# A change to a kernel

A Trainium2 kernel in raw Bass. Each change is traced through the code before it is run; then its result is given, and at the end why.

## The inputs

From the reference program:

~~~python
kernel_name = 'mk_hybrid_d1_jaxref_r4_46b8cd'
~~~

The reference program's inputs, by name, type and shape:

~~~text
L0_attn_a_hidden_states: float32 [8, 1024, 256]
L0_attn_a_alpha: float32 [1, 1, 256]
L0_attn_a_fc_w: float32 [256, 256]
L0_attn_a_fc_b: float32 [256]
L0_attn_a_fc_r_w: float32 [256, 256]
L0_attn_a_fc_r_b: float32 [256]
L0_attn_a_fc_i_w: float32 [256, 256]
L0_attn_a_fc_i_b: float32 [256]
L0_attn_a_fc_gate_w: float32 [256, 256]
L0_attn_a_fc_gate_b: float32 [256]
L0_attn_a_norm_w: float32 [256]
L0_attn_a_norm2_w: float32 [256]
L0_attn_a_mlp_gate_w: float32 [768, 256]
L0_attn_a_mlp_gate_b: float32 [768]
L0_attn_a_mlp_fc_w: float32 [768, 256]
L0_attn_a_mlp_fc_b: float32 [768]
L0_attn_a_out_w: float32 [256, 768]
L0_attn_a_out_b: float32 [256]
L0_attn_b_W_in: float32 [256, 1024]
L0_attn_b_conv_w: float32 [512, 4]
L0_attn_b_conv_b: float32 [512]
L0_attn_b_W_x: float32 [512, 48]
L0_attn_b_W_dt: float32 [16, 512]
L0_attn_b_b_dt: float32 [512]
L0_attn_b_A_log: float32 [512, 16]
L0_attn_b_D: float32 [512]
L0_attn_b_W_out: float32 [512, 256]
L0_ffn_norm_weight: float32 [256]
L0_ffn_router_weight: float32 [16, 256]
L0_ffn_router_bias: float32 [16]
L0_ffn_fc1_weight: float32 [16, 1024, 256]
L0_ffn_fc1_bias: float32 [16, 1024]
L0_ffn_fc2_weight: float32 [16, 256, 1024]
L0_ffn_fc2_bias: float32 [16, 256]
~~~

## The kernel

This version passes the check below. Parts that the changes do not touch are left out, as marked.

~~~python
from contextlib import ExitStack
import concourse.bass as bass
from concourse import mybir
F32 = mybir.dt.float32
BF16 = mybir.dt.bfloat16
F16 = mybir.dt.float16
U32 = mybir.dt.uint32
ALU = mybir.AluOpType
ACT = mybir.ActivationFunctionType
AX_X = mybir.AxisListType.X
P = 128
D = 256
KD = D // P
B, L = 8, 1024
T = B * L
CH = 512
NCH = T // CH
TB = CH // P
H3 = 3 * D
KM = H3 // P
E, F, CAP = 16, 1024, T // 16
KF = F // P
DI, NS, DTR, KC = 2 * D, 16, D // 16, 4
KI = DI // P
# ... lines 25 to 32 left out
    def wait(self, eng, sem, count, least=1):
# ... lines 34 to 39 left out
def recurrence_block(nc, x_in, x_out, w):
    x_rows = x_in.rearrange("(c t p) d -> c p t d", p=P, t=TB)
# ... lines 42 to 49 left out
    with ExitStack() as ctx:
        def sb(name, shape, dt=F32):
            return ctx.enter_context(nc.sbuf_tensor("a_" + name, shape, dt))
        def sem(name):
            return nc.alloc_semaphore("a_" + name)
        w_proj = sb("w_proj", [P, KD, 4, D])
        w_mlp = sb("w_mlp", [P, KD, 2, H3])
        w_out = sb("w_out", [P, KM, D])
        table = sb("table", [P, ncols])
        outb = sb("outb", [P, D])
        ident = sb("ident", [P, P])
        mean_w = sb("mean_w", [P, P])
        one = sb("one", [P, 1])
        eps6 = sb("eps6", [P, 1])
        sp = sb("sp", [P, 6, KD])
        xt = sb("xt", [P, 2, TB, D])
        u_rows = sb("u_rows", [P, TB, D])
        h_rows = sb("h_rows", [P, TB, D])
        xr = sb("xr", [P, TB, D])
# ... lines 69 to 76 left out
        u_cols = sb("u_cols", [P, 2, KD, CH])
# ... lines 78 to 80 left out
        decay = sb("decay", [P, KD, CH])
# ... lines 82 to 85 left out
        gate = sb("gate", [P, KD, CH])
# ... lines 87 to 94 left out
        RING = 4
        ring = ctx.enter_context(nc.psum_tensor("a_ring", [P, RING, CH], F32))
        ps_out = ctx.enter_context(nc.psum_tensor("a_ps_out", [P, 2, CH], F32))
        ps_tr = ctx.enter_context(nc.psum_tensor("a_ps_tr", [P, 2, CH], F32))
        table_in, proj_in, weights_in = sem("table_in"), sem("proj_in"), sem("weights_in")
        setup = sem("setup")
        alpha_abs, alpha_exp, alpha_ln = sem("alpha_abs"), sem("alpha_exp"), sem("alpha_ln")
        consts = sem("consts")
        ident0 = sem("ident0")
        x_loaded = [sem("x_loaded0"), sem("x_loaded1")]
# ... lines 105 to 107 left out
        stats_ready, std_ready, rows_ready = sem("stats_ready"), sem("std_ready"), sem("rows_ready")
# ... lines 109 to 120 left out
        NW = 4
# ... lines 122 to 449 left out
def experts_block(nc, tag, x_tab, rows_tab, share_tab, list_tab, w):
    NT = T // P
    NJ = P // E
    NQ = NT // NJ
    SPAN = NQ * P
    LO, HI = 32, CAP // 32
    DIG = 2 * HI
# ... lines 457 to 459 left out
    XB = 4
# ... lines 461 to 463 left out
    with ExitStack() as ctx:
        def sb(name, shape, dt=F32):
            return ctx.enter_context(nc.sbuf_tensor(tag + name, shape, dt))
        def sem(name):
            return nc.alloc_semaphore(tag + name)
        def ps(name, shape):
            return ctx.enter_context(nc.psum_tensor(tag + name, shape, F32))
        ident = sb("ident", [P, P])
# ... lines 472 to 494 left out
        before = sb("before", [P, P])
# ... lines 496 to 502 left out
        count = sb("count", [P, 1])
# ... lines 504 to 513 left out
        part = sb("part", [P, NT, E])
# ... lines 515 to 534 left out
        with ExitStack() as routing:
            xt = routing.enter_context(nc.sbuf_tensor(tag + "xt", [P, XB, TB, D], F32))
            xn = routing.enter_context(nc.sbuf_tensor(tag + "xn", [P, 2, TB, D], F32))
            xcols = routing.enter_context(nc.sbuf_tensor(tag + "xcols", [P, 2, KD, CH], F32))
        hot_lo = sb("hot_lo", [P, NT, MAXG, LO], BF16)
        hot_hi = sb("hot_hi", [P, NT, MAXG, HI], BF16)
        RING = 4
        ring = ps("ring", [P, RING, CH])
        ps_tr = ps("ps_tr", [P, 2, CH])
        ps_y = ps("ps_y", [P, 2, CH])
        weights_in, consts, ident0 = sem("weights_in"), sem("consts"), sem("ident0")
        x_loaded = [sem(f"x_loaded{n}") for n in range(XB)]
        rows_stored = [sem("rows_stored0"), sem("rows_stored1")]
        stats_steps, t_steps, passed = sem("stats_steps"), sem("t_steps"), sem("passed")
        stats_ready, std_ready, rows_ready = sem("stats_ready"), sem("std_ready"), sem("rows_ready")
        scale_ready, router_zero, warm_set = sem("scale_ready"), sem("router_zero"), sem("warm_set")
# ... lines 551 to 553 left out
        soft, exp_in, exp_done = sem("soft"), sem("exp_in"), sem("exp_done")
# ... lines 555 to 561 left out
        w_in = [sem("w_in0"), sem("w_in1")]
# ... lines 563 to 571 left out
        def experts(eng, stages, first=-2):
# ... lines 573 to 1032 left out
def state_space_block(nc, x_in, x_out, w):
    NH = B * L // CH
    STEPS = 2 * NS
    LAST = NH * STEPS
    RING = 7
    BANKS = 3
    BC = 2 * NS
    XD = 3 * BC + DTR
    PAD = KC - 1
    ADD_LAG = 3
    x_rows = x_in.rearrange("(c t p) d -> c p t d", p=P, t=TB)
# ... lines 1044 to 1050 stand in the diff
             6: (("b", 11, 0), ("project", 1, 1)), 7: (("b", 12, 1), ("convolve", 0, 0)), 8: (("c", 3, 1),),
             9: (("b", 13, 1), ("project", 2, 0)), 10: (("b", 14, 1), ("convolve", 1, 0)), 11: (("b", 15, 1),),
             12: (("c", 4, 1), ("project", 3, 0)), 13: (("convolve", 2, 1),), 15: (("convolve", 3, 0),),
             17: (("gate", 0, 1),), 18: (("gate", 1, 0),), 19: (("gate", 2, 1),), 20: (("xdbl", 0, 0),),
# ... lines 1055 to 1065 stand in the diff
            return 1 <= H <= NH
        if name == "back":
            return 1 <= H <= NH
        if name in ("b", "c") and s < NS:
            return 0 <= H < NH
# ... lines 1071 to 1081 left out
    for H in range(NH + 1):
# ... lines 1083 to 1087 left out
    def by_pool(m):
        return m % NS in BY_POOL
# ... lines 1090 to 1093 left out
    with ExitStack() as ctx:
        def sb(name, shape, dt=F32):
            return ctx.enter_context(nc.sbuf_tensor("b_" + name, shape, dt))
        def sem(name):
            return nc.alloc_semaphore("b_" + name)
        def ps(name, shape):
            return ctx.enter_context(nc.psum_tensor("b_" + name, shape, F32))
        w_in = sb("w_in", [P, KD, 2 * DI])
        w_x = sb("w_x", [P, KI, XD])
        w_dt = sb("w_dt", [P, DI])
        w_out = sb("w_out", [P, KI, D])
        taps = sb("taps", [P, KI, KC])
        tab = sb("tab", [P, 3, KI])
        a_log = sb("a_log", [P, KI, NS])
        ident = sb("ident", [P, P])
        diag_conv = sb("diag_conv", [P, KI, KC, P])
        pick_i = sb("pick_i", [P, BC], U32)
        pick_r = sb("pick_r", [P, 2], U32)
        pick_f = sb("pick_f", [P, BC])
        pick_rf = sb("pick_rf", [P, 1])
        pick = sb("pick", [P, BC], BF16)
        one = sb("one", [P, 1])
        eps = sb("eps", [P, 1])
        zeros = sb("zeros", [P, KI, PAD])
        xt = sb("xt", [P, TB, D])
        stats = sb("stats", [P, NH * TB, 6])
        mv = sb("mv", [P, NH * TB, 2])
        inv = sb("inv", [P, NH * TB])
        inv_sq = sb("inv_sq", [P, NH * TB])
        shift = sb("shift", [P, NH * TB])
        u_cols = sb("u_cols", [P, KD, CH])
        xin = sb("xin", [P, KI, PAD + CH])
        tail = sb("tail", [P, KI, PAD])
        soft = xin[:, :, 0:CH]
        xc = sb("xc", [P, 2, KI, CH])
        xc_d = sb("xc_d", [P, 2, CH])
        sres = sb("sres", [P, 2, TB, DI])
        xd = sb("xd", [P, CH])
        minus_mid = sb("minus_mid", [P, 3 * BC], BF16)
        minus_low = sb("minus_low", [P, 3 * BC], BF16)
        parts = sb("parts", [P, 2, CH], BF16)
        delta = sb("delta", [P, 2, KI, CH])
        du = sb("du", [P, 2, KI, CH])
        b_all = sb("b_all", [P, NS, CH])
        c_some = sb("c_some", [P, NP, CH])
        carry = sb("carry", [P, STEPS, 2])
        hc = sb("hc", [P, RING, 2, CH])
        yg = sb("yg", [P, TB, 2 * P])
        yg_cols = sb("yg_cols", [P, KI, CH])
        xr = sb("xr", [P, TB, D])
        yo = sb("yo", [P, TB, D])
        ps_y = ps("ps_y", [P, TB, 2 * P])
# ... lines 1146 to 1157 stand in the diff
        xc_ready, gates_ready, xc_d_ready = sem("xc_ready"), sem("gates_ready"), sem("xc_d_ready")
        high_ready, dt_ready, mid_left, mid_ready, low_left = sem("high_ready"), sem("dt_ready"), sem("mid_left"), sem("mid_ready"), sem("low_left")
        soft_exp, soft_ready = sem("soft_exp"), sem("soft_ready")
        delta_ready, du_ready = sem("delta_ready"), sem("du_ready")
        c_done = sem("c_done")
        a_ready, dbu_ready, scanned, carried = sem("a_ready"), sem("dbu_ready"), sem("scanned"), sem("carried")
# ... lines 1164 to 1171 stand in the diff
        def bank_of(G, name, k):
            return bank_no[G, name, k][0]
        def wait_filled(eng, G, name, k):
            b, n = bank_no[G, name, k]
            eng.wait_ge(side_done[b], n + 1)
        def wait_taken(eng, G, name, k):
            b, n = bank_no[G, name, k]
            eng.wait_ge(side_read[b], n + 1)
        block = ctx.enter_context(nc.Block())
# ... lines 1181 to 1198 stand in the diff
                    wait_filled(eng, G, "turn", 1)
                    eng.dma_start(xt[:, :, :], x_rows[G + 1]).then_inc(x_loaded, 16)
                if G < 2:
                    continue
                wait_filled(eng, G - 2, "out", TB - 1)
                if G - 1 < NH:
                    eng.dma_start(xr[:, :, :], x_rows[G - 1]).then_inc(xr_loaded, 16)
                for t in range(TB):
                    wait_taken(eng, G - 2, "out", t)
                eng.dma_start(y_rows[G - 2], yo[:, :, :]).then_inc(y_stored, 16)
            eng.wait_ge(y_stored, 16 * NH)
        @block.gpsimd
        def _(eng):
            eng.memset(ident[:, :], 0.0).then_inc(ident0, 1)
# ... lines 1213 to 1218 stand in the diff
            eng.iota(pick_r[:, 0:1], [[0, 1]], base=0, channel_multiplier=1).then_inc(consts, 1)
            eng.memset(zeros[:, :, :], 0.0).then_inc(consts, 1)
            eng.memset(minus_mid[:, :], 0.0).then_inc(consts, 1)
            eng.memset(minus_low[:, :], 0.0).then_inc(consts, 1)
            def softplus(G, i):
                par, pair = G % 2, slice(2 * i, 2 * i + 2)
                eng.wait_ge(soft_ready, G + 1)
                eng.tensor_tensor(delta[:, par, pair], delta[:, par, pair], soft[:, pair], ALU.add).then_inc(delta_ready, 1)
            def times_x(G, i):
# ... lines 1228 to 1238 stand in the diff
                if 0 <= u < LAST:
                    Hu, su = divmod(u, STEPS)
                    i, n = divmod(su, NS)
                    after(eng, added, u - RING + 1)
                    if i == 0:
                        wait_taken(eng, Hu, "b", n)
                    if n == 0:
                        eng.wait_ge(du_ready, 2 * Hu + i + 1)
# ... lines 1247 to 1249 left out
                if 0 <= u < LAST and by_pool(u):
                    k = BY_POOL.index(u % NS)
                    eng.wait_ge(scanned, 2 * u + 2)
                    if u % STEPS < NS:
                        wait_taken(eng, u // STEPS, "c", k)
                    if u // STEPS % 2 == 0:
                        eng.wait_ge(carried, STEPS * (u // STEPS // 2) + u % STEPS + 1)
# ... lines 1257 to 1262 stand in the diff
                    if s == 28:
                        softplus(H + 1, 0)
                    if s == 29:
                        times_x(H + 1, 0)
# ... lines 1267 to 1269 left out
        def _(eng):
            eng.preload_act_table_set("natural_log_exp_and_others")
            def read_out(G, name, k):
                par = G % 2
                b = bank_of(G, name, k)
                wait_filled(eng, G, name, k)
                src, done = side[:, b], side_read[b]
                if name == "turn":
                    eng.activation(u_cols[:, k], src, ACT.Copy).then_inc(done, 1)
                elif name == "project":
                    if k == 0:
                        after(eng, delta_ready, 2 * G)
                        if G % 2:
                            eng.wait_ge(tail_saved, G)
                        front = tail if G % 2 else zeros
                        eng.activation(xin[:, :, 0:PAD], front[:, :, :], ACT.Copy)
                    eng.activation(xin[:, k, PAD:PAD + CH], src, ACT.Copy).then_inc(done, 1)
# ... lines 1287 to 1300 stand in the diff
                elif name == "back":
                    eng.activation(yg_cols[:, k], src, ACT.Copy).then_inc(done, 1)
# ... lines 1303 to 1315 stand in the diff
                    wait_taken(eng, H, "gate", 3)
                    eng.activation(sres[:, H % 2], sres[:, H % 2], ACT.Silu).then_inc(gates_ready, 1)
                if H + 1 < NH:
                    wait_taken(eng, H + 1, "convolve", 3)
                    eng.activation(tail[:, :, :], xin[:, :, CH:CH + PAD], ACT.Copy).then_inc(tail_saved, 1)
                    eng.activation(xc[:, (H + 1) % 2], xc[:, (H + 1) % 2], ACT.Silu).then_inc(xc_ready, 1)
                eng.preload_act_table_set("natural_log_exp_and_others")
            def high(G):
                b = bank_of(G, "xdbl", 0)
                wait_filled(eng, G, "xdbl", 0)
                if G >= 1:
                    after(eng, c_done, dve_before[STEPS * (G - 1)])
                eng.activation(parts[0:3 * BC, G % 2], side[0:3 * BC, b], ACT.Copy).then_inc(high_ready, 1)
                eng.activation(xd[3 * BC:XD, :], side[3 * BC:XD, b], ACT.Copy).then_inc(dt_ready, 1)
            def middle(G):
                eng.wait_ge(mid_left, G + 1)
                eng.activation(parts[0:3 * BC, G % 2], side[0:3 * BC, bank_of(G, "xdbl", 0)], ACT.Copy).then_inc(mid_ready, 1)
            def low(G):
                b = bank_of(G, "xdbl", 0)
                eng.wait_ge(low_left, G + 1)
                eng.activation(parts[0:3 * BC, G % 2], side[0:3 * BC, b], ACT.Copy).then_inc(side_read[b], 1)
            def times_d(turn):
                G, i = divmod(turn, 2)
                eng.wait_ge(xc_ready, G + 1)
                if turn:
                    eng.wait_ge(added, NS * (turn - 1) + 1)
                for j in range(2):
                    c = 2 * i + j
# ... lines 1344 to 1355 stand in the diff
                eng.wait_ge(inv_ready, 3 * batch + 1)
                eng.activation(inv[:, of], inv[:, of], ACT.Exp, scale=-0.5).then_inc(inv_ready, 1)
# ... lines 1358 to 1366 stand in the diff
            def decay(q):
                m, j = divmod(q, 2)
                H, s = divmod(m, STEPS)
                i, n = divmod(s, NS)
                if n == 0 and j == 0:
                    eng.wait_ge(delta_ready, 2 * H + i + 1)
# ... lines 1373 to 1402 stand in the diff
                    Hf, sf = divmod(m - ago, STEPS)
                    for name, k in fills_of(Hf, sf):
                        if name != "xdbl" and PARTS.get(name, 1) == ago:
                            read_out(goal(Hf, name, k), name, k)
                if H < NH - 1:
                    if s == 22:
                        high(H + 1)
                    if s == 23:
                        middle(H + 1)
                    if s == 24:
                        low(H + 1)
# ... lines 1414 to 1419 stand in the diff
                    silus(H)
                if H < NH - 1:
                    if s == 22:
                        times_d(2 * H + 2)
# ... lines 1424 to 1430 left out
        def _(eng):
            eng.wait_ge(consts, 8)
            def bank_free(G, name, k):
                b, n = bank_no[G, name, k]
                after(eng, side_read[b], n)
# ... lines 1436 to 1443 stand in the diff
                    mm = eng.matmul(side[:, b], diag_conv[:, k, tap], xin[:, k, tap:tap + CH], start=tap == 0, stop=tap == KC - 1)
                if taps_now[-1] == KC - 1:
                    mm.then_inc(side_done[b], 1)
            def xdbl(G, kbs):
                b = bank_of(G, "xdbl", 0)
                if kbs[0] == 0:
                    eng.wait_ge(xc_ready, G + 1)
                    bank_free(G, "xdbl", 0)
                for kb in kbs:
                    mm = eng.matmul(side[0:XD, b], w_x[:, kb], xc[:, G % 2, kb], start=kb == 0, stop=kb == KI - 1,
                                    skip_group_check=True)
                if kbs[-1] == KI - 1:
                    mm.then_inc(side_done[b], 1)
            def take_off(G, minus, ready, left):
                eng.wait_ge(ready, G + 1)
                eng.matmul(side[0:3 * BC, bank_of(G, "xdbl", 0)], minus[0:3 * BC, :], parts[0:3 * BC, G % 2],
                           start=False, stop=True, skip_group_check=True).then_inc(left, 1)
            def fill(G, name, k):
# ... lines 1462 to 1466 left out
                if name == "turn":
                    eng.wait_ge(rows_ready, G + 1)
                    bank_free(G, name, k)
                    for t in range(TB):
                        mm = eng.transpose(dst[:, t * P:t * P + P], xt[:, t, k * P:k * P + P], ident[:, :])
                elif name == "project":
# ... lines 1473 to 1480 stand in the diff
                elif name == "gate":
                    bank_free(G, name, k)
                    for kb in range(KD):
                        mm = eng.matmul(dst, u_cols[:, kb, k * P:k * P + P], w_in[:, kb, DI:2 * DI],
                                        start=kb == 0, stop=kb == KD - 1)
                elif name == "delta":
                    eng.wait_ge(dt_ready, G + 1)
                    bank_free(G, name, k)
                    mm = eng.matmul(dst, w_dt[3 * BC:XD, k * P:k * P + P], xd[3 * BC:XD, :], start=True, stop=True)
                elif name in ("b", "c"):
# ... lines 1491 to 1493 left out
                    mm = eng.matmul(dst, pick[0:3 * BC, n:n + 1].broadcast_to([3 * BC, P]), parts[0:3 * BC, G % 2],
                                    start=True, stop=True)
                elif name == "back":
                    eng.wait_ge(y_read, 2 * G + k // 2 + 1)
                    bank_free(G, name, k)
                    for t in range(TB):
                        mm = eng.transpose(dst[:, t * P:t * P + P], yg[:, t, (k % 2) * P:(k % 2) * P + P], ident[:, :])
                else:
# ... lines 1502 to 1507 stand in the diff
                        mm = eng.matmul(dst[:, 0:D], yg_cols[:, c, k * P:k * P + P], w_out[:, c],
                                        start=False, stop=c == KI - 1)
                mm.then_inc(side_done[b], 1)
            def start_sum(turn):
                H, i = divmod(turn, 2)
                after(eng, y_read, turn)
                eng.wait_ge(xc_d_ready, turn + 1)
# ... lines 1515 to 1518 left out
            def add(m):
# ... lines 1520 to 1525 left out
                for j in range(2):
                    for t in range(TB):
                        mm = eng.matmul(ps_y[:, t, j * P:j * P + P], hc[:, m % RING, j, t * P:t * P + P], ident[:, :],
                                        start=False, stop=m % NS == NS - 1, is_transpose=True, skip_group_check=True)
                mm.then_inc(added, 1)
            def spread_c(m):
                H, n = m // STEPS, NS + m % NS
# ... lines 1533 to 1546 stand in the diff
                if 0 <= m - ADD_LAG < LAST and not turned:
                    add(m - ADD_LAG)
                if H < NH - 1:
                    if s == 21:
                        xdbl(H + 1, range(KI // 2, KI))
                    if s == 22:
# ... lines 1553 to 1558 stand in the diff
                for name, k in fills_of(H, s):
                    G = goal(H, name, k)
                    if name == "convolve":
                        convolve(G, k, range(0, KC // 2))
                    elif name == "xdbl":
                        xdbl(G, range(0, KI // 2))
                    else:
# ... lines 1566 to 1572 stand in the diff
            def norm(G, tile):
                for t in range(TB):
                    ins = eng.bn_stats(stats[:, G * TB + t], tile[:, t])
                return ins
            def norm_sums(batch, of):
                eng.wait_ge(ln_steps, 5 * batch + 1)
                for n in range(of.start, of.stop):
                    ins = eng.bn_aggr(mv[:, n], stats[:, n])
                ins.then_inc(ln_steps, 1)
            def norm_shift(batch, of):
                eng.wait_ge(inv_ready, 3 * batch + 3)
                eng.scalar_tensor_tensor(inv_sq[:, of], mv[:, of, 1], LN_EPS, inv_sq[:, of], ALU.add, ALU.mult).then_inc(ln_steps, 1)
                eng.wait_ge(ln_steps, 5 * batch + 3)
                eng.tensor_scalar(inv_sq[:, of], inv_sq[:, of], -0.5, 1.5, ALU.mult, ALU.add).then_inc(ln_steps, 1)
                eng.wait_ge(ln_steps, 5 * batch + 4)
# ... lines 1588 to 1619 stand in the diff
                    eng.wait_ge(dbu_ready, m + 1)
                eng.wait_ge(a_ready, 2 * m + j + 1)
                first = carry[:, s, j:j + 1] if H % 2 else 0.0
                h = hc[:, m % RING, j]
                eng.tensor_tensor_scan(h, ps_a[:, (2 * m + j) % BANKS], h, first, ALU.mult, ALU.add).then_inc(scanned, 1)
# ... lines 1625 to 1643 left out
            for m in range(LAST + ADD_LAG + 1):
# ... lines 1645 to 1650 left out
                    scan(m, 0)
                if 1 <= m <= LAST and (m - 1) // STEPS % 2 == 0:
                    keep_carry(m - 1)
                if m < LAST:
# ... lines 1655 to 1660 stand in the diff
    share_tab = nc.dram_tensor("share_tab", (T, E), F32, kind="Internal").ap()
    list_tab = nc.dram_tensor("list_tab", (E, CAP), U32, kind="Internal").ap()
    with nc.cleanup_on_exit():
        recurrence_block(nc, w["x"], x1, w)
# ... lines 1665 to 1712 left out
~~~

## The check

Each version is built for the chip and then run in the instruction-level simulator with its race detector on. The run must end, and the outputs must be finite and agree with the reference within bounds. A version can fail by a data race, a semaphore race, a deadlock, NaN or inf, wrong values, a read of memory that it has not written, or a refusal by the build. The simulator fills memory that was never written with NaN and refuses most reads of bytes that still belong to an earlier tile.

## Change 1, to the kernel above

~~~diff
--- before.py
+++ after.py
@@ -1044,7 +1044,10 @@
     y_rows = x_out.rearrange("(c t p) d -> c p t d", p=P, t=TB)
     BY_POOL = (2, 5, 8, 11, 14)
     NP = len(BY_POOL)
-    FIRST_ROWS, OTHER_ROWS = slice(0, TB), slice(TB, NH * TB)
+    NORM_ROWS = (slice(0, TB), slice(TB, 2 * TB), slice(2 * TB, NH * TB))
+    BY_DVE = (1, 2, 3)
+    PROJECTED = BY_DVE + (0,)
+    WARM = 24
     EARLY_B, EARLY_C = 6, 3
     FILLS = {0: (("back", 0, 0), ("back", 1, 1)), 1: (("turn", 0, 0), ("turn", 1, 1)), 2: (("b", 6, 0), ("b", 7, 1)),
              3: (("b", 8, 0), ("b", 9, 1)), 4: (("back", 2, 0), ("back", 3, 1)), 5: (("b", 10, 0), ("project", 0, 1)),
@@ -1055,11 +1058,9 @@
              22: (("delta", 0, 1),), 23: (("delta", 1, 1),), 24: (("delta", 2, 1), ("gate", 3, 0)), 25: (("b", 0, 1), ("delta", 3, 0)),
              26: (("b", 1, 1), ("c", 0, 0)), 27: (("b", 2, 1), ("out", 0, 0)), 28: (("b", 3, 1), ("out", 1, 0)),
              29: (("b", 4, 1), ("out", 2, 0)), 30: (("b", 5, 1), ("out", 3, 0)), 31: (("c", 1, 1), ("c", 2, 0))}
-    FIRST = (("turn", 0, 0), ("turn", 1, 1), ("project", 0, 0), ("convolve", 0, 1), ("project", 1, 0), ("convolve", 1, 1),
-             ("project", 2, 0), ("convolve", 2, 1), ("project", 3, 0), ("convolve", 3, 1), ("xdbl", 0, 0),
-             ("delta", 0, 1), ("delta", 1, 1), ("delta", 2, 1), ("delta", 3, 0), ("b", 0, 1), ("b", 1, 0), ("b", 2, 1),
-             ("b", 3, 0), ("b", 4, 1), ("b", 5, 0), ("c", 0, 1), ("c", 1, 0), ("c", 2, 1),
-             ("gate", 0, 0), ("gate", 1, 1), ("gate", 2, 0), ("gate", 3, 1))
+    FIRST = (("xdbl", 0, 0), ("b", 0, 1), ("b", 1, 0), ("b", 2, 1), ("b", 3, 0), ("b", 4, 1), ("b", 5, 0), ("c", 0, 1),
+             ("c", 1, 0), ("c", 2, 1), ("gate", 0, 0), ("gate", 1, 1), ("gate", 2, 0), ("gate", 3, 1))
+    FIRST_LATE = {0: (("c", 1), ("c", 2), ("gate", 0), ("gate", 1)), 1: (("gate", 2), ("gate", 3))}
     PARTS = {"convolve": 2}
     def has(H, s, name, k):
         if name == "out" or (name == "back" and k >= 2):
@@ -1146,12 +1147,24 @@
         ps_a = ps("ps_a", [P, BANKS, CH])
         ps_c = ps("ps_c", [P, CH])
         side = ps("side", [P, 2, CH])
-        room = [hc[:, r].rearrange("p a (t d) -> p (a t) d", d=D) for r in range(RING)]
-        room += [tile[:, 1, 2 * i:2 * i + 2].rearrange("p a (t d) -> p (a t) d", d=D) for tile in (delta, du, xc) for i in range(2)]
-        room += [yg[:, :, :], yo[:, :, :], xr[:, :, :]]
+        def rows_of(tile):
+            return tile.rearrange("p a (t d) -> p (a t) d", d=D)
+        room = [rows_of(b_all[:, 12:14]), rows_of(c_some[:, 3:5]), rows_of(b_all[:, 14:16]), rows_of(xc[:, 1, 0:2]), rows_of(xc[:, 1, 2:4]),
+                rows_of(sres[:, 1, 0:2]), rows_of(sres[:, 1, 2:4]), yg[:, :, :], rows_of(delta[:, 1, 0:2]), rows_of(delta[:, 1, 2:4]),
+                rows_of(du[:, 1, 0:2]), rows_of(du[:, 1, 2:4]), yo[:, :, :], xr[:, :, :]]
+        ROOMS = len(room)
+        by_bank = [ps_a[:, 0], ps_a[:, 1], ps_a[:, 2], ps_c[:, :]]
+        wide_y = ps_y[:, :, :].rearrange("p (a b) d -> p a (b d)", a=2)
+        first_delta_bank = [wide_y[:, 0], wide_y[:, 1], ps_c[:, :], ps_a[:, 2]]
         weights_in, consts, ident0 = sem("weights_in"), sem("consts"), sem("ident0")
         setup, a_exp = sem("setup"), sem("a_exp")
-        x_loaded, x_seen = sem("x_loaded"), sem("x_seen")
+        x_loaded, x_seen, room_free = sem("x_loaded"), [sem(f"x_seen{n}") for n in range(4)], sem("room_free")
+        first_rows, first_turn, first_u, first_u_dve = sem("first_rows"), sem("first_turn"), sem("first_u"), sem("first_u_dve")
+        first_project, first_xin, first_conv, conv_steps, conv_dve = (sem("first_project"), sem("first_xin"), sem("first_conv"),
+                                                                     sem("conv_steps"), sem("conv_dve"))
+        first_xc, first_delta, first_abs, first_relu = sem("first_xc"), sem("first_delta"), sem("first_abs"), sem("first_relu")
+        first_exp, first_soft, warm_set = sem("first_exp"), sem("first_soft"), sem("warm_set")
+        taps_in, proj_in, out_in = sem("taps_in"), sem("proj_in"), sem("out_in")
         ln_steps, inv_ready, stats_ready, rows_ready = sem("ln_steps"), sem("inv_ready"), sem("stats_ready"), sem("rows_ready")
         side_done, side_read = [sem("side_done0"), sem("side_done1")], [sem("side_read0"), sem("side_read1")]
         tail_saved = sem("tail_saved")
@@ -1164,8 +1177,8 @@
         times_c_dve, times_c_pool, added = sem("times_c_dve"), sem("times_c_pool"), sem("added")
         y_read = sem("y_read")
         xr_loaded, y_stored = sem("xr_loaded"), sem("y_stored")
-        NW = 7
-        SETUP = 3 + KI + 2
+        NW = 3
+        SETUP, DIAGS = 4, 5
         def after(eng, sem, count):
             if count > 0:
                 eng.wait_ge(sem, count)
@@ -1181,18 +1194,18 @@
         @block.sync
         def _(eng):
             eng.dma_start(xt[:, :, :], x_rows[0]).then_inc(x_loaded, 16)
-            eng.dma_start(w_in[:, :, :], w["b_in"].rearrange("(k p) n -> p k n", p=P)).then_inc(weights_in, 16)
-            eng.dma_start(taps[:, :, :], w["b_taps"].rearrange("(k p) n -> p k n", p=P)).then_inc(weights_in, 16)
-            eng.dma_start(tab[:, :, :], w["b_tab"]).then_inc(weights_in, 16)
+            eng.dma_start(taps[:, :, :], w["b_taps"].rearrange("(k p) n -> p k n", p=P)).then_inc(taps_in, 16)
+            eng.dma_start(tab[:, :, :], w["b_tab"]).then_inc(taps_in, 16)
+            eng.dma_start(w_in[:, :, :], w["b_in"].rearrange("(k p) n -> p k n", p=P)).then_inc(proj_in, 16)
+            eng.dma_start(a_log[:, :, :], w["b_a_log"].rearrange("(k p) n -> p k n", p=P)).then_inc(weights_in, 16)
             eng.dma_start(w_x[:, :, :], w["b_x"].rearrange("(k p) n -> p k n", p=P)).then_inc(weights_in, 16)
             eng.dma_start(w_dt[3 * BC:XD, :], w["b_dt"]).then_inc(weights_in, 16)
-            eng.dma_start(a_log[:, :, :], w["b_a_log"].rearrange("(k p) n -> p k n", p=P)).then_inc(weights_in, 16)
-            eng.dma_start(w_out[:, :, :], w["b_out"].rearrange("(k p) n -> p k n", p=P)).then_inc(weights_in, 16)
-            for G in range(1, NH):
-                eng.dma_start(room[G - 1], x_rows[G]).then_inc(x_seen, 16)
-            wait_filled(eng, 0, "turn", 1)
+            eng.wait_ge(first_turn, KD)
             eng.dma_start(xt[:, :, :], x_rows[1]).then_inc(x_loaded, 16)
-            eng.wait_ge(stats_ready, 2)
+            for n in range(ROOMS):
+                eng.dma_start(room[n], x_rows[2 + n]).then_inc(x_seen[n // 4], 16)
+            eng.dma_start(w_out[:, :, :], w["b_out"].rearrange("(k p) n -> p k n", p=P)).then_inc(out_in, 16)
+            eng.wait_ge(stats_ready, 3)
             eng.dma_start(xr[:, :, :], x_rows[0]).then_inc(xr_loaded, 16)
             for G in range(1, NH + 2):
                 if G + 1 < NH:
@@ -1213,6 +1226,7 @@
             eng.wait_ge(ident0, 1)
             eng.affine_select(out=ident[:, :], in_=ident[:, :], compare_op=ALU.not_equal, fill=1.0,
                               base=0, pattern=[[-1, P]], channel_multiplier=1).then_inc(consts, 1)
+            eng.memset(parts[:, 0], 0.0).then_inc(warm_set, 1)
             eng.memset(eps[:, :], LN_EPS).then_inc(consts, 1)
             eng.memset(one[:, :], 1.0).then_inc(consts, 1)
             eng.iota(pick_i[:, :], [[1, BC]], base=0, channel_multiplier=0).then_inc(consts, 1)
@@ -1228,11 +1242,9 @@
                 par, pair = G % 2, slice(2 * i, 2 * i + 2)
                 eng.wait_ge(delta_ready, 2 * G + i + 1)
                 eng.wait_ge(xc_ready, G + 1)
+                if G == 1:
+                    eng.wait_ge(room_free, 11 + i)
                 eng.tensor_tensor(du[:, par, pair], delta[:, par, pair], xc[:, par, pair], ALU.mult).then_inc(du_ready, 1)
-            softplus(0, 0)
-            times_x(0, 0)
-            softplus(0, 1)
-            eng.wait_ge(stats_ready, 2)
             for m in range(-2, LAST + 2):
                 H, s = divmod(m, STEPS)
                 u = m + 2
@@ -1257,6 +1269,8 @@
                     eng.tensor_tensor(hc[:, u % RING], hc[:, u % RING],
                                       c_some[:, k].unsqueeze(1).broadcast_to([P, 2, CH]),
                                       ALU.mult).then_inc(times_c_pool, 1)
+                if H == 0 and s == 1:
+                    softplus(0, 1)
                 if 0 <= H < NH and s == 2:
                     times_x(H, 1)
                 if 0 <= H < NH - 1:
@@ -1287,14 +1301,20 @@
                 elif name == "convolve":
                     if k == 0:
                         after(eng, du_ready, 2 * (G - 1))
+                    if G == 1 and k in (0, 2):
+                        eng.wait_ge(room_free, 4 + k // 2)
                     eng.activation(xc[:, par, k], src, ACT.Identity, bias=tab[:, 0, k:k + 1]).then_inc(done, 1)
                 elif name == "gate":
                     if k == 0:
                         after(eng, y_read, 2 * (G - 1))
+                        if G == 1:
+                            eng.wait_ge(room_free, 7)
                     eng.activation(sres[:, par, k], src, ACT.Copy).then_inc(done, 1)
                 elif name == "delta":
                     if k == 0:
                         after(eng, du_ready, 2 * (G - 1))
+                        if G == 1:
+                            eng.wait_ge(room_free, 10)
                     bias = tab[:, 1, k:k + 1]
                     eng.activation(delta[:, par, k], src, ACT.Relu, bias=bias)
                     eng.activation(soft[:, k], src, ACT.Abs, bias=bias).then_inc(done, 1)
@@ -1303,13 +1323,19 @@
                 elif name == "out":
                     if k == 0:
                         after(eng, y_stored, 16 * G)
+                        if G == 0:
+                            eng.wait_ge(room_free, 13)
                     eng.activation(yo[:, k], src[:, 0:D], ACT.Copy).then_inc(done, 1)
                 elif name == "b":
                     after(eng, dbu_ready, STEPS * (G - 1) + NS + k + 1)
+                    if G == 0 and k in (12, 14):
+                        eng.wait_ge(room_free, 1 if k == 12 else 3)
                     eng.activation(b_all[:, k], src, ACT.Copy).then_inc(done, 1)
                 elif name == "c":
                     if G >= 1:
                         eng.wait_ge(times_c_pool, pool_before[STEPS * (G - 1) + NS + BY_POOL[k]] + 1)
+                    elif k == 3:
+                        eng.wait_ge(room_free, 2)
                     eng.activation(c_some[:, k], src, ACT.Copy).then_inc(done, 1)
             def silus(H):
                 if H >= 0:
@@ -1344,12 +1370,17 @@
                     ins = eng.activation(xc_d[:, j], xc[:, G % 2, c], ACT.Copy, scale=tab[:, 2, c:c + 1])
                 ins.then_inc(xc_d_ready, 1)
             def soft_exps(G):
+                if G == 0:
+                    eng.wait_ge(first_abs, KI)
+                    eng.activation(soft[:, 2:4], soft[:, 2:4], ACT.Exp, scale=-1.0).then_inc(soft_exp, 1)
+                    return
                 wait_taken(eng, G, "delta", 2)
                 wait_taken(eng, G, "delta", 3)
                 eng.activation(soft, soft, ACT.Exp, scale=-1.0).then_inc(soft_exp, 1)
             def soft_logs(G):
                 eng.wait_ge(soft_exp, G + 1)
-                eng.activation(soft, soft, ACT.Ln, bias=one[:, 0:1]).then_inc(soft_ready, 1)
+                now = soft[:, 2:4] if G == 0 else soft
+                eng.activation(now, now, ACT.Ln, bias=one[:, 0:1]).then_inc(soft_ready, 1)
             def norm_scale(batch, of):
                 eng.wait_ge(ln_steps, 5 * batch + 2)
                 eng.activation(inv[:, of], mv[:, of, 1], ACT.Ln, bias=eps[:, 0:1]).then_inc(inv_ready, 1)
@@ -1358,9 +1389,9 @@
                 eng.wait_ge(inv_ready, 3 * batch + 2)
                 eng.activation(inv_sq[:, of], inv[:, of], ACT.Square).then_inc(inv_ready, 1)
             def norm_rows(G):
-                eng.wait_ge(stats_ready, min(G, 1) + 1)
+                eng.wait_ge(stats_ready, min(G, 2) + 1)
                 eng.wait_ge(x_loaded, 16 * G + 16)
-                for t in range(TB):
+                for t in range(TB if G else TB // 2):
                     n = G * TB + t
                     ins = eng.activation(xt[:, t], xt[:, t], ACT.Identity, bias=shift[:, n:n + 1], scale=inv[:, n:n + 1])
                 ins.then_inc(rows_ready, 1)
@@ -1373,30 +1404,54 @@
                 after(eng, scanned, q - BANKS + 1)
                 eng.activation(ps_a[:, q % BANKS], delta[:, H % 2, 2 * i + j], ACT.Exp,
                                scale=a_log[:, 2 * i + j, n:n + 1]).then_inc(a_ready, 1)
+            def first_abs_of(k):
+                eng.wait_ge(first_delta, k + 1)
+                eng.activation(soft[:, k], first_delta_bank[k], ACT.Abs, bias=tab[:, 1, k:k + 1]).then_inc(first_abs, 1)
             eng.wait_ge(consts, 8)
-            norm_scale(0, FIRST_ROWS)
+            norm_scale(0, NORM_ROWS[0])
             norm_rows(0)
+            eng.activation(xin[:, :, 0:PAD], zeros[:, :, :], ACT.Copy)
+            eng.wait_ge(first_turn, 1)
+            eng.activation(u_cols[:, 0], wide_y[:, 0], ACT.Copy).then_inc(first_u, 1)
             eng.wait_ge(weights_in, 16 * NW)
             eng.activation(a_log[:, :, :], a_log[:, :, :], ACT.Exp).then_inc(a_exp, 1)
+            eng.preload_act_table_set("silu_and_others")
+            for n, k in enumerate(PROJECTED):
+                eng.wait_ge(first_project, n + 1)
+                eng.activation(xin[:, k, PAD:PAD + CH], by_bank[n], ACT.Copy).then_inc(first_xin, 1)
+            eng.wait_ge(first_xin, KI)
+            eng.activation(tail[:, :, :], xin[:, :, CH:CH + PAD], ACT.Copy).then_inc(tail_saved, 1)
+            for n, k in enumerate(BY_DVE):
+                eng.wait_ge(conv_dve, n + 1)
+                eng.activation(xc[:, 0, k], xc[:, 0, k], ACT.Silu).then_inc(first_xc, 1)
+            eng.wait_ge(first_conv, 1)
+            eng.wait_ge(taps_in, 32)
+            eng.activation(xc[:, 0, 0], wide_y[:, 0], ACT.Silu, bias=tab[:, 0, 0:1]).then_inc(xc_ready, 1)
+            eng.preload_act_table_set("natural_log_exp_and_others")
+            wait_filled(eng, 0, "xdbl", 0)
+            eng.activation(xd[3 * BC:XD, :], side[3 * BC:XD, bank_of(0, "xdbl", 0)], ACT.Copy).then_inc(dt_ready, 1)
+            norm_scale(1, NORM_ROWS[1])
+            for k in (0, 1):
+                first_abs_of(k)
+            eng.wait_ge(first_abs, 2)
+            eng.activation(soft[:, 0:2], soft[:, 0:2], ACT.Exp, scale=-1.0).then_inc(first_exp, 1)
+            eng.wait_ge(first_exp, 1)
+            eng.activation(soft[:, 0:2], soft[:, 0:2], ACT.Ln, bias=one[:, 0:1]).then_inc(first_soft, 1)
+            for k in (2, 3):
+                first_abs_of(k)
+            for k in (0, 1):
+                read_out(0, "b", k)
             eng.wait_ge(setup, SETUP)
-            for name, k, b in FIRST:
-                if name == "xdbl":
-                    silus(-1)
-                    high(0)
-                    middle(0)
-                    continue
-                if name == "b" and k == 0:
-                    soft_exps(0)
-                    soft_logs(0)
-                if name == "gate" and k == 0:
-                    for q in range(3):
-                        decay(q)
-                read_out(0, name, k)
-                if name == "delta" and k == 0:
-                    low(0)
-            times_d(0)
-            norm_scale(1, OTHER_ROWS)
-            norm_rows(1)
+            eng.wait_ge(first_relu, KI)
+            for q in range(3):
+                decay(q)
+            for k in (2, 3):
+                read_out(0, "b", k)
+            soft_exps(0)
+            soft_logs(0)
+            for k in (4, 5):
+                read_out(0, "b", k)
+            read_out(0, "c", 0)
             for m in range(LAST + STEPS):
                 H, s = divmod(m, STEPS)
                 for ago in (2, 1):
@@ -1414,6 +1469,13 @@
                 for q in (2 * m + 3, 2 * m + 4):
                     if q < 2 * LAST:
                         decay(q)
+                if m == 0:
+                    times_d(0)
+                    norm_rows(1)
+                for name, k in FIRST_LATE.get(m, ()):
+                    read_out(0, name, k)
+                if m == 18:
+                    norm_scale(2, NORM_ROWS[2])
                 if H < NH and s == 9:
                     times_d(2 * H + 1)
                 if H < NH and s == 17:
@@ -1436,8 +1498,8 @@
             def convolve(G, k, taps_now):
                 b = bank_of(G, "convolve", k)
                 if taps_now[0] == 0:
-                    if G == 0 and k == 0:
-                        eng.wait_ge(setup, SETUP)
+                    if G == 1 and k == 0:
+                        eng.wait_ge(setup, DIAGS)
                     wait_taken(eng, G, "project", k)
                     bank_free(G, "convolve", k)
                 for tap in taps_now:
@@ -1473,8 +1535,6 @@
                     if k == 0:
                         wait_taken(eng, G, "turn", 0)
                         wait_taken(eng, G, "turn", 1)
-                        if G == 0:
-                            eng.wait_ge(weights_in, 16 * NW)
                     bank_free(G, name, k)
                     for kb in range(KD):
                         mm = eng.matmul(dst, w_in[:, kb, k * P:k * P + P], u_cols[:, kb], start=kb == 0, stop=kb == KD - 1)
@@ -1502,6 +1562,8 @@
                     for c in range(KI):
                         wait_taken(eng, G, "back", c)
                     bank_free(G, name, k)
+                    if G == 0 and k == 0:
+                        eng.wait_ge(out_in, 16)
                     eng.wait_ge(xr_loaded, 16 * (G + 1))
                     eng.matmul(dst[:, 0:D], ident[:, :], xr[:, k], start=True, stop=False)
                     for c in range(KI):
@@ -1533,14 +1595,49 @@
                 after(eng, times_c_dve, dve_before[m])
                 eng.matmul(ps_c[:, :], pick[0:3 * BC, n:n + 1].broadcast_to([3 * BC, P]), parts[0:3 * BC, H % 2],
                            start=True, stop=True).then_inc(c_done, 1)
-            for name, k, b in FIRST:
-                if name == "xdbl":
-                    xdbl(0, range(KI))
+            eng.wait_ge(warm_set, 1)
+            for n in range(WARM):
+                eng.matmul(ps_a[:, 2], parts[:, 0, 0:P], parts[:, 0], start=True, stop=True)
+            eng.wait_ge(rows_ready, 1)
+            eng.wait_ge(first_rows, 1)
+            for k in range(KD):
+                for t in range(TB):
+                    mm = eng.transpose(wide_y[:, k, t * P:t * P + P], xt[:, t, k * P:k * P + P], ident[:, :])
+                mm.then_inc(first_turn, 1)
+            eng.wait_ge(proj_in, 16)
+            eng.wait_ge(first_u, 1)
+            eng.wait_ge(first_u_dve, 1)
+            for n, k in enumerate(PROJECTED):
+                for kb in range(KD):
+                    mm = eng.matmul(by_bank[n], w_in[:, kb, k * P:k * P + P], u_cols[:, kb], start=kb == 0, stop=kb == KD - 1)
+                mm.then_inc(first_project, 1)
+            eng.wait_ge(setup, 3)
+            eng.wait_ge(first_xin, KI)
+            for tap in range(KC):
+                mm = eng.matmul(wide_y[:, 0], diag_conv[:, 0, tap], xin[:, 0, tap:tap + CH], start=tap == 0, stop=tap == KC - 1)
+            mm.then_inc(first_conv, 1)
+            eng.wait_ge(weights_in, 16 * NW)
+            b = bank_of(0, "xdbl", 0)
+            for n, kb in enumerate(PROJECTED):
+                if kb == 0:
+                    eng.wait_ge(xc_ready, 1)
+                else:
+                    eng.wait_ge(first_xc, n + 1)
+                mm = eng.matmul(side[0:XD, b], w_x[:, kb], xc[:, 0, kb], start=n == 0, stop=n == KI - 1, skip_group_check=True)
+            mm.then_inc(side_done[b], 1)
+            eng.wait_ge(dt_ready, 1)
+            for k in range(KI):
+                eng.matmul(first_delta_bank[k], w_dt[3 * BC:XD, k * P:k * P + P], xd[3 * BC:XD, :],
+                           start=True, stop=True).then_inc(first_delta, 1)
+                if k == 1:
                     take_off(0, minus_mid, high_ready, mid_left)
-                    continue
-                fill(0, name, k)
-                if name == "delta" and k == 0:
-                    take_off(0, minus_low, mid_ready, low_left)
+            take_off(0, minus_low, mid_ready, low_left)
+            for k in range(EARLY_B):
+                fill(0, "b", k)
+            fill(0, "c", 0)
+            eng.wait_ge(first_abs, KI)
+            eng.wait_ge(first_relu, KI)
+            spread_c(0)
             for m in range(LAST + STEPS):
                 H, s = divmod(m, STEPS)
                 turned = s % NS == ADD_LAG
@@ -1553,6 +1650,8 @@
                         take_off(H + 1, minus_mid, high_ready, mid_left)
                     if s == 23:
                         take_off(H + 1, minus_low, mid_ready, low_left)
+                for name, k in FIRST_LATE.get(m, ()):
+                    fill(0, name, k)
                 for name, k in fills_of(H, s - 1):
                     if name == "convolve":
                         convolve(goal(H, name, k), k, range(KC // 2, KC))
@@ -1566,7 +1665,7 @@
                         fill(G, name, k)
                 if 0 <= m - ADD_LAG < LAST and turned:
                     add(m - ADD_LAG)
-                if m < LAST and not by_pool(m):
+                if 0 < m < LAST and not by_pool(m):
                     spread_c(m)
         @block.vector
         def _(eng):
@@ -1588,32 +1687,65 @@
                 eng.tensor_tensor(inv[:, of], inv[:, of], inv_sq[:, of], ALU.mult).then_inc(ln_steps, 1)
                 eng.wait_ge(ln_steps, 5 * batch + 5)
                 eng.scalar_tensor_tensor(shift[:, of], mv[:, of, 0], -1.0, inv[:, of], ALU.mult, ALU.mult).then_inc(stats_ready, 1)
+            def diagonals(c):
+                for k in range(KC):
+                    ins = eng.tensor_scalar(diag_conv[:, c, k], ident[:, :], taps[:, c, k:k + 1], None, ALU.mult)
+                return ins
+            def part(ready, count, done):
+                b = bank_of(0, "xdbl", 0)
+                eng.wait_ge(ready, count)
+                eng.tensor_copy(parts[0:3 * BC, 0], side[0:3 * BC, b]).then_inc(done, 1)
+            def first_relu_of(k):
+                eng.wait_ge(first_delta, k + 1)
+                eng.tensor_scalar(delta[:, 0, k], first_delta_bank[k], tab[:, 1, k:k + 1], 0.0, ALU.add, ALU.max).then_inc(first_relu, 1)
+            eng.wait_ge(consts, 8)
+            eng.tensor_copy(pick_f[:, :], pick_i[:, :])
+            eng.tensor_scalar(pick_r[:, 1:2], pick_r[:, 0:1], BC - 1, None, ALU.bitwise_and).then_inc(setup, 1)
+            eng.tensor_scalar(minus_mid[0:3 * BC, BC:], ident[0:3 * BC, BC:3 * BC], -1.0, None, ALU.mult)
+            eng.wait_ge(setup, 1)
+            eng.tensor_copy(pick_rf[:, :], pick_r[:, 1:2]).then_inc(setup, 1)
+            eng.tensor_scalar(minus_low[0:3 * BC, 2 * BC:], ident[0:3 * BC, 2 * BC:3 * BC], -1.0, None, ALU.mult)
+            eng.wait_ge(setup, 2)
+            eng.tensor_scalar(pick[:, :], pick_f[:, :], pick_rf[:, 0:1], None, ALU.is_equal)
             eng.wait_ge(x_loaded, 16)
             norm(0, xt[:, :, :]).then_inc(ln_steps, 1)
-            norm_sums(0, FIRST_ROWS)
-            norm_shift(0, FIRST_ROWS)
-            eng.wait_ge(consts, 8)
-            eng.wait_ge(weights_in, 16 * NW)
-            eng.tensor_copy(pick_f[:, :], pick_i[:, :])
-            eng.tensor_scalar(pick_r[:, 1:2], pick_r[:, 0:1], BC - 1, None, ALU.bitwise_and).then_inc(setup, 1)
-            eng.wait_ge(setup, 1)
-            eng.tensor_copy(pick_rf[:, :], pick_r[:, 1:2]).then_inc(setup, 1)
-            eng.wait_ge(setup, 2)
-            eng.tensor_scalar(pick[:, :], pick_f[:, :], pick_rf[:, 0:1], None, ALU.is_equal).then_inc(setup, 1)
-            for c in range(KI):
-                for k in range(KC):
-                    ins = eng.tensor_scalar(diag_conv[:, c, k], ident[:, :], taps[:, c, k:k + 1], None, ALU.mult)
-                ins.then_inc(setup, 1)
-            eng.tensor_scalar(minus_mid[0:3 * BC, BC:], ident[0:3 * BC, BC:3 * BC], -1.0, None, ALU.mult)
-            eng.tensor_scalar(minus_low[0:3 * BC, 2 * BC:], ident[0:3 * BC, 2 * BC:3 * BC], -1.0, None, ALU.mult).then_inc(setup, 1)
+            norm_sums(0, NORM_ROWS[0])
+            norm_shift(0, NORM_ROWS[0])
+            eng.wait_ge(stats_ready, 1)
+            for t in range(TB // 2, TB):
+                ins = eng.tensor_scalar(xt[:, t], xt[:, t], inv[:, t:t + 1], shift[:, t:t + 1], ALU.mult, ALU.add)
+            ins.then_inc(first_rows, 1)
+            eng.wait_ge(taps_in, 32)
+            diagonals(0).then_inc(setup, 1)
+            eng.wait_ge(first_turn, KD)
+            eng.tensor_copy(u_cols[:, 1], wide_y[:, 1]).then_inc(first_u_dve, 1)
             eng.wait_ge(a_exp, 1)
             eng.tensor_scalar(a_log[:, :, :], a_log[:, :, :], -1.0, None, ALU.mult).then_inc(setup, 1)
-            for G in range(1, NH):
-                eng.wait_ge(x_seen, 16 * (NH - 1))
-                last = norm(G, room[G - 1])
-            last.then_inc(ln_steps, 1)
-            norm_sums(1, OTHER_ROWS)
-            norm_shift(1, OTHER_ROWS)
+            for n, k in enumerate(BY_DVE):
+                now = xc[:, 0, k]
+                eng.wait_ge(first_xin, n + 1)
+                eng.tensor_scalar(now, xin[:, k, 0:CH], taps[:, k, 0:1], tab[:, 0, k:k + 1], ALU.mult, ALU.add).then_inc(conv_steps, 1)
+                for tap in range(1, KC):
+                    eng.wait_ge(conv_steps, (KC - 1) * n + tap)
+                    eng.scalar_tensor_tensor(now, xin[:, k, tap:tap + CH], taps[:, k, tap:tap + 1], now,
+                                             ALU.mult, ALU.add).then_inc(conv_steps if tap < KC - 1 else conv_dve, 1)
+            eng.wait_ge(x_loaded, 32)
+            norm(1, xt[:, :, :]).then_inc(ln_steps, 1)
+            norm_sums(1, NORM_ROWS[1])
+            part(side_done[bank_of(0, "xdbl", 0)], 1, high_ready)
+            for k in (0, 1):
+                first_relu_of(k)
+            part(mid_left, 1, mid_ready)
+            for k in (2, 3):
+                first_relu_of(k)
+            part(low_left, 1, side_read[bank_of(0, "xdbl", 0)])
+            norm_shift(1, NORM_ROWS[1])
+            eng.wait_ge(first_soft, 1)
+            eng.wait_ge(first_relu, KI)
+            eng.tensor_tensor(delta[:, 0, 0:2], delta[:, 0, 0:2], soft[:, 0:2], ALU.add).then_inc(delta_ready, 1)
+            eng.wait_ge(delta_ready, 1)
+            eng.wait_ge(xc_ready, 1)
+            eng.tensor_tensor(du[:, 0, 0:2], delta[:, 0, 0:2], xc[:, 0, 0:2], ALU.mult).then_inc(du_ready, 1)
             def scan(m, j):
                 H, s = divmod(m, STEPS)
                 if j == 0:
@@ -1655,6 +1787,18 @@
                     scan(m, 1)
                 if 1 <= m <= LAST and not by_pool(m - 1):
                     times_c(m - 1)
+                if m == 0:
+                    for c in range(1, KI):
+                        ins = diagonals(c)
+                    ins.then_inc(setup, 1)
+                if 1 <= m <= ROOMS:
+                    n = m - 1
+                    eng.wait_ge(x_seen[n // 4], 16 * min(4, ROOMS - n // 4 * 4))
+                    norm(m + 1, room[n]).then_inc(room_free if m < ROOMS else ln_steps, 1)
+                if m == ROOMS + 1:
+                    norm_sums(2, NORM_ROWS[2])
+                if m == ROOMS + 6:
+                    norm_shift(2, NORM_ROWS[2])
 def program(nc, w, out):
     x1 = nc.dram_tensor("x1", (T, D), F32, kind="Internal").ap()
     rows_tab = nc.dram_tensor("rows_tab", (T, D), F32, kind="Internal").ap()
~~~

### Trace

1. Hunks in order.
- Constants: three norm batches, `BY_DVE`, `PROJECTED=(1,2,3,0)`, `WARM`; a shorter `FIRST`, plus `FIRST_LATE`.
- `room` gives up `hc` and now lies on b_all, c_some, xc, sres, yg, delta, du, yo, xr. PSUM views are added over ps_y, ps_a, ps_c, with about two dozen new semaphores; NW=3, SETUP=4, DIAGS=5.
- Sync: DMA order and split weight semaphores. Pool: memset of `parts`, moved softplus, `room_free` waits. ACT: `room_free` waits and a new prologue.
- PE: warm-up, direct first block, `spread_c(0)` moved. DVE: first block by hand, norms inside the scan loop.

2. Rooms. NH=8192/512=16 and ROOMS=14. Room n gets `x_rows[2 + n]`; DVE at m=n+1 calls `norm(m + 1, room[n])`, so tile n+2, last 15. The waits are 64, 64, 64, and for n=12,13 `min(4, 14-12)`=2, so 32. Each demands the full count of its own semaphore, so no partial DMA count passes it. This agrees.

3. Is each room released before its owner writes it? For rooms 0 to 12, `room_free` reaches n+1 when room n is read.
- b_all 12/14 (rooms 0, 2) wait 1/3; c_some 3 (room 1) waits 2; xc[1] halves (rooms 3, 4) wait 4/5.
- sres (5, 6) waits 7; delta (8, 9) waits 10; du (10, 11) waits 11/12 on Pool; yo (12) waits 13.
- xr (13) is covered by `eng.wait_ge(stats_ready, 3)` on sync.
- yg (7) has no wait. Its writer is not printed; if it is DVE, the norm at m=8 stands before a turn's end in its stream, and whether a wait orders the two is open. The printed `y_read` waits fit that, though the line itself is left out.

4. Norm counters. Batch 1: ln_steps 6, 7, then 8 to 10. Batch 2: the norm at m=14 gives 11 and m=15 gives 12. ACT at m=18 waits `5 * batch + 2`=12 and produces inv_ready 7 to 9; DVE at m=20 waits 9. ACT's decay at m=18 needs scanned at most 38, which DVE gives at m=18. The ACT call of norm_rows(2) is not printed; it would block only if placed before m=18.

5. xt. ACT normalises rows 0,1 and DVE rows 2,3, both after stats_ready 1. PE waits rows_ready 1 and first_rows 1. Sync reloads after first_turn 2; norm_rows(1) then gives rows_ready 2, which is what turn G=1 waits for.

6. PSUM in the prologue. ps_y is 4 KiB, so `wide_y[:,0]` and `[:,1]` are one bank each. ACT reads bank view 0 and DVE view 1. The projections write ps_a 0, 1, 2 and ps_c. The convolution overwrites wide_y 0 after `first_u`; delta overwrites it after xc_ready 1, wide_y 1 after first_u_dve, and ps_c and ps_a 2 after first_xin 4. The warm matmuls read `parts`, memset over all 128 partitions and signalled by warm_set, and nothing reads their output.

7. DVE convolution. conv_steps gains three per n; tap waits are 3n+1, 3n+2, 3n+3, so 1,2,3 first and 7,8,9 last. The fourth result goes to conv_dve. The bias enters once through `tab[:, 0, k]`; channel 0 gets it in the Silu. The tail is copied from xin after first_xin 4, and tail_saved 1 matches the G=1 wait.

8. Does `soft`, which aliases xin, overwrite live data? ACT has waited conv_dve 3 and first_conv 1 before any Abs writes it. Project G=1 waits delta_ready 2, and Pool's softplus at m=1 supplies the second count.

9. xdbl. PE takes kb 1,2,3,0 with first_xc 1,2,3 then xc_ready 1. ACT copies side[96:112] while DVE may read side[0:96] of the same bank. These are quadrant 3 against quadrants 0 to 2; the Trainium skill's PSUM page says different quadrants of one bank may be accessed together. PE waits dt_ready before take_off. The mid_left, mid_ready, low_left chain alternates without a cycle: delta 0,1, take_off, delta 2,3, take_off, against DVE part, relu 0,1, part, relu 2,3, part.

10. Can ACT and DVE touch one bank together in delta? ACT runs `eng.wait_ge(first_delta, k + 1)` then Abs of `first_delta_bank[k]`; DVE waits on the same count and reads the same bank and quadrants. Nothing orders the two. The skill's PSUM page says read against read also raises PSUM_COLLISION on silicon. No data is written here, so an ordinary overlap test finds no conflicting pair; only a detector counting read pairs by bank would report it. On schedule, ACT first runs norm_scale(1), so k=0 may separate, but k=2,3 can coincide. This remains open.

11. delta_ready and du_ready now have two engines incrementing. DVE gives delta_ready 1. ACT's decay(0) waits it before soft_logs(0), and Pool's softplus waits soft_ready 1, so count 2 cannot come first. For du_ready, Pool waits 1 at u=0 before adding its own. side_read[0]'s first count is DVE's; ACT's next needs b1, which PE fills only after count 1. high_ready and mid_ready pass through the same chains.

12. Banks. FIRST gives bank 0: xdbl, b1, b3, b5, c1, gate0, gate2; bank 1: b0, b2, b4, c0, c2, gate1, gate3. PE fills b0 to b5, c0, then m=0: c1, c2, gate0, gate1, then m=1: gate2, gate3, turn. ACT reads in that order, its turn reads coming at m=2. u_cols is therefore overwritten only after gate3 was filled.

13. Start of the scan. ACT decays 0 to 2 wait setup 4 and relu 4. setup counts pick_r 1, pick_rf 2, diagonals(0) 3, a_log 4, the other diagonals 5; PE waits 5 at convolve G=1. Pool's u=0 needs b0 and du_ready 1, both given. DVE scan(0) frees decays 3 and 4, and ACT m=0 then serves the late fills. `spread_c(0)` waits abs and relu before writing ps_c, and the loop's `0 < m` avoids a repeat. No cycle appears.

14. Weights: weights_in has three DMAs, so 48; taps_in two, so 32; w_in and w_out wait 16 each before use. No SBUF tensor is added. The total number of semaphores cannot be formed from the printed lines.

15. Weighing: buffers, counts and orders close. The riskiest new access is the paired PSUM read of step 10. As a race on data it closes, since both are reads and PE and ACT wait `first_abs` and/or `first_relu` before overwriting. A bank-level read check would make it B. The more likely forecast is a pass.

Verdict before the run: it passes the check (chance of passing: 66 in 100).

### Result

The version failed with a data race.

~~~text
PsumBankConflict: PSUM bank conflict (core 0): Activation READ(b_ps_y) and the earlier DVE READ(b_ps_y) both use PSUM bank 0, partitions 0-31, and nothing orders them: the earlier instruction is DVE instruction #1454 and engine Activation is only synchronized with DVE instructions through #1452.
Prior Instruction I-22483 : DVE TensorScalarPtr wait:S[b_first_delta]>=1 out=[dt.float32@b_delta_set:[[4096, 128], [1, 512]]] in=[dt.float32@b_ps_y_set:[[1024, 128], [1, 512]], dt.float32@b_tab_set+4:[[12, 128], [1, 1]], 0] op0=AluOpType.add reverse0=False op1=AluOpType.max reverse1=False apply_transpose=False is_tensor_scalar_addr=False is_scalar_tensor_tensor=False is_tensor_tensor_scan=False negate_second_output=False  update:S[b_first_relu]++1
Current Instruction I-8773 : ACT Activation wait:S[b_first_delta]>=1 out=[dt.float32@b_xin_set:[[2060, 128], [1, 512]]] in=[dt.float32@b_ps_y_set:[[1024, 128], [1, 512]], dt.float32@b_tab_set+4:[[12, 128], [1, 1]], 1, 0] func=ActivationFunctionType.Abs  update:S[b_first_abs]++1
~~~

## Trying a fix

Step 10 found this pair: the Abs (b_first_abs) and DVE's add/max (b_first_relu) both read ps_y bank 0 on first_delta>=1; ACT knows DVE only through #1452, not #1454. ACT must wait first_relu k + 1, which covers all four banks and leaves DVE's chain unchanged.

~~~diff
--- before.py
+++ after.py
@@ -1406,4 +1406,5 @@
                                scale=a_log[:, 2 * i + j, n:n + 1]).then_inc(a_ready, 1)
             def first_abs_of(k):
+                eng.wait_ge(first_relu, k + 1)
                 eng.wait_ge(first_delta, k + 1)
                 eng.activation(soft[:, k], first_delta_bank[k], ACT.Abs, bias=tab[:, 1, k:k + 1]).then_inc(first_abs, 1)
~~~

Each Abs now follows the DVE read of its bank, so all four pairs are ordered. No cycle appears: DVE's four relus need PE's deltas, take_off and norm_scale(1)'s predecessors, none of which waits for an Abs. Only DVE raises first_relu, so its counts are sound. The other prologue banks look ordered on recount. The remaining risk is a fault hidden behind this one, such as room 7, whose yg writer is not printed. Chance of passing: 82 in 100.

The patched version failed with a data race.

~~~text
RaceCondition: Single-core race (core 0)
WRITE(b_ps_a) without proper synchronization with prior op READ(b_ps_a) which is Activation instruction #560, but this WRITE is only synchronized with Activation instructions through #558.
Prior Instruction I-8787 : ACT Activation wait:S[b_first_delta]>=4 out=[dt.float32@b_xin_set+1545:[[2060, 128], [1, 512]]] in=[dt.float32@b_ps_a_set+1024:[[1536, 128], [1, 512]], dt.float32@b_tab_set+7:[[12, 128], [1, 1]], 1, 0] func=ActivationFunctionType.Abs  update:S[b_first_abs]++1
Current Instruction I-8797 : ACT Activation out=[dt.float32@b_ps_a_set+1024:[[1536, 128], [1, 512]]] in=[dt.float32@b_delta_set:[[4096, 128], [1, 512]], 0, dt.float32@b_a_log_set+1:[[64, 128], [1, 1]], 0] func=ActivationFunctionType.Exp  update:S[b_a_ready]++1
~~~

### A second try, on top of the first

The PsumBankConflict is gone, so the first cause and patch held; another fault that it hid now shows. The prior access is ACT #560, the Abs of k=3, which reads `first_delta_bank[3]`, that is ps_a bank 2 (offset 1024). The current one is ACT's own Exp in `decay(2)`, which writes ps_a bank 2 and is synchronized with ACT only through #558. That fits the Ln: DVE waits first_soft 1 before delta_ready 1, which `decay(0)` waits. Neither first_relu nor setup covers the last two Abs. `soft_exps(0)` waits first_abs 4, but after the decays. The change put delta bank 3 on ps_a[2], so the repair must wait first_abs KI before the decays. Banks 0 and 1 are already covered by `eng.wait_ge(first_xin, KI)`; PE waits first_abs KI before `spread_c(0)`.

~~~diff
--- before.py
+++ after.py
@@ -1444,4 +1444,5 @@
                 read_out(0, "b", k)
             eng.wait_ge(setup, SETUP)
+            eng.wait_ge(first_abs, KI)
             eng.wait_ge(first_relu, KI)
             for q in range(3):
~~~

All four Abs stand earlier in ACT's stream, and they alone raise first_abs, so the wait for 4 is satisfiable and brings no cycle or new count. It completes the Abs of k=3 before decay(2) overwrites bank 2. A recount of other same-engine reuse in the prologue finds waits for xin, soft, parts, delta and xt. What remains is a later fault in the scan loop, where room 7's yg writer and some lines are not printed. Chance of passing: 80 in 100.

The patched version passed the check.

The run confirms that both orders suffice together; nothing was run on a chip. Both faults are cured. ACT and DVE can no longer overlap their reads of one delta bank, a pairing that was the conflict itself. The first try's "The other prologue banks look ordered on recount" was false: `decay(2)` rewrote ps_a bank 2 unordered after the last Abs. The `first_delta` wait in `first_abs_of` is now redundant.

## Why change 1 failed

The deciding rule is on the Trainium skill's PSUM page: two engines on one bank and quadrant at once collide, reads against reads included. Before the change one engine, ACT, ran both the Relu and the Abs of a delta out of `side`, so no second reader existed.

The second fault's rule is the checker's: ACT's place in its own stream does not order its write after its own earlier read, so a wait or an explicit drain must. Before the change the deltas stayed in `side`, which no decay writes.

A chip could be harmed by the first fault: that page measures PSUM_COLLISION, status 1004 and mostly wrong data for a ScalarE read with a VectorE read when the streams overlap. Whether these two overlap in time there is not run.

The trace in hindsight. Step 10 stated "Nothing orders the two" and cited the read-against-read rule, then left the place open on the guess that "an ordinary overlap test finds no conflicting pair". Step 15 closed it "as a race on data", setting aside a documented hardware rule. That rule and the identical waits were enough to forecast a failure.

The remark that norm_scale(1) means "k=0 may separate" was also weak: elapsed time is no ordering, and k=0 is the pair reported.

Step 15 also said that PE and ACT wait "`first_abs` and/or `first_relu` before overwriting". For ACT the waits that stood before the decays were `first_relu` 4 and `first_abs` 2, and the second covers only the first two Abs. Step 13's "ACT decays 0 to 2 wait setup 4 and relu 4" agrees with the code, but `first_relu` counts DVE's reads and says nothing of ACT's last two Abs. The second run showed this gap, and the patched version closes it.

Step 9 applied the bank rule correctly to xdbl, quadrant 3 against 0 to 2, so the rule was in hand.

Step 4's remark that an unprinted norm_rows(2) "would block only if placed before m=18" was too narrow. DVE's `norm_shift(2, NORM_ROWS[2])` stands after `scan(20, 1)`, which needs decay 41, and ACT issues that decay at m=19. A norm_rows(2) at m=18 would block too.

To carry over. When a change lets two engines access the same PSUM bank in the same quadrant, check for an order between those two accesses themselves, even if both are reads and both wait on the same producer. With no order this checker reports a conflict, and on a chip the two collide if they overlap in time. Before the same bytes of the bank are written again, this checker also wants every earlier read of them ordered before the write, the writing engine's own reads included.
